# A change to a kernel

A Trainium2 kernel in raw Bass. Each change is traced through the code before it is run; then its result is given, and at the end why.

## The inputs

From the reference program:

~~~python
kernel_name = 'mk_seq_postln_d1_jaxref_r8_a51fd0'
~~~

The reference program's inputs, by name, type and shape:

~~~text
L0_attn_x: float32 [4, 1024, 128]
L0_attn_w_aq: float32 [128, 8, 128]
L0_attn_w_ak: float32 [128, 8, 128]
L0_attn_w_av: float32 [128, 8, 128]
L0_attn_w_ao: float32 [8, 128, 128]
L0_ffn_w1_w: float32 [512, 128]
L0_ffn_w1_s: float32 [512]
L0_ffn_w2_w: float32 [512, 128]
L0_ffn_w2_s: float32 [512]
L0_ffn_h1_w: float32 [512, 512]
L0_ffn_h1_s: float32 [512]
L0_ffn_h2_w: float32 [512, 512]
L0_ffn_h2_s: float32 [512]
L0_ffn_w3_w: float32 [128, 512]
L0_ffn_w3_s: float32 [128]
~~~

## The kernel

This version passes the check below. Parts that the changes do not touch are left out, as marked.

~~~python
from contextlib import ExitStack
import concourse.bass as bass
import numpy as np
# ... lines 4 to 9 stand in the diff
B, T, M = 4, 1024, 128
H, D = 8, 128
HID = 512
P = 128
BANK = 512
HEADS = B * H
PAIRS = HEADS // 2
NI = T // P
CHUNKS = T // BANK
TOKENS = B * T
BLOCKS = TOKENS // P
HT = HID // P
# ... lines 22 to 44 stand in the diff
            return ctx.enter_context(nc.semaphore(name))
# ... lines 46 to 64 stand in the diff
    pvo = pre.enter_context(nc.psum_tensor("pvo", [P, 2 * BANK], F32))
# ... lines 66 to 72 stand in the diff
            sp.dma_start(raw_w[:, 2], w_vT).then_inc(vo_loaded, 16)
            sp.dma_start(raw_w[:, 3], w_o).then_inc(vo_loaded, 16)
            sp.dma_start(raw_w[:, 0], w_q).then_inc(qk_loaded, 16)
            sp.dma_start(raw_w[:, 1], w_k).then_inc(qk_loaded, 16)
# ... lines 77 to 86 stand in the diff
            nc.gpsimd.memset(rT[:], 0.0)
        @block.scalar
        def _(act):
            for b in range(B):
                act.dma_start(raw_x[:, b], xT[:, b * T:(b + 1) * T]).then_inc(x_loaded[b], 16)
            act.wait_ge(warm_zero, 1)
            nc.scalar.activation(warm[:], warm[:], ACT.Exp)
# ... lines 94 to 106 stand in the diff
        @block.tensor
        def _(pe):
            pe.wait_ge(vo_loaded, 32)
            for h in range(H):
                last = nc.tensor.matmul(pvo[:, h * P:(h + 1) * P], raw_w[:, 2, h * P:(h + 1) * P],
                                        raw_w[:, 3, h * P:(h + 1) * P], start=True, stop=True)
            last.then_inc(vo_ready, 1)
        @block.vector
        def _(dve):
            def x_low_part(b):
                dve.wait_ge(x_high, b + 1)
                nc.vector.tensor_tensor(x_parts[:, b, 1], raw_x[:, b], x_parts[:, b, 0].bitcast(F32),
# ... lines 119 to 146 stand in the diff
    neg_max = sb("neg_max", [P, 2 * NI])
    row_sum = sb("row_sum", [P, 2 * NI])
    inv_sum = sb("inv_sum", [P, 2 * NI])
    score_ps = ctx.enter_context(nc.psum_tensor("score_ps", [P, 2, 2 * BANK], F32))
    ring_ps = ctx.enter_context(nc.psum_tensor("ring_ps", [P, RING_BANKS, BANK], F32))
    pv_ps = ctx.enter_context(nc.psum_tensor("pv_ps", [P, BANK], F32))
    scores_ready = (sem("scores_ready"), NI)
    max_ready = (sem("max_ready"), NI)
    exp_done = (sem("exp_done"), NI)
    inv_ready = (sem("inv_ready"), NI)
    probs_ready = (sem("probs_ready"), NI)
# ... lines 158 to 177 stand in the diff
        return head[0], head[1] + by
    def parity(head):
        return head[1] % 2
    def exists(head):
        n = number(head)
        return not isinstance(n, int) or 0 <= n < HEADS
    def wait_for(eng, signal, head, nth):
# ... lines 185 to 190 stand in the diff
    def earlier(head, nth, by, each):
        return step_on(head, (nth - by) // each), (nth - by) % each
    def run_pairs(eng, pair_body):
        pair_body(0)
        with eng.Fori(1, PAIRS - 1) as pair:
            pair_body(pair)
        pair_body(PAIRS - 1)
    def steps(pair, body):
# ... lines 199 to 221 stand in the diff
            ins = nc.tensor.matmul(out_ap, left[a], right[b], start=first and i == 0, stop=last and i == 2)
        return ins
    with nc.Block() as block:
# ... lines 225 to 258 stand in the diff
                wait_for(pe, rope_low, head, 1 if ib < 4 else 3)
                wait_for(pe, exp_done, *earlier(head, ib, 2, NI))
                q, k = ([qk[:, parity(head), which, part] for part in range(2)] for which in range(2))
                width = (ib + 1) * P
                for c0 in range(0, width, BANK):
                    cols = slice(c0, min(c0 + BANK, width))
                    dst = score_ps[:, ib % 2, cols]
                    left = [a[:, ib * P:(ib + 1) * P] for a in q]
# ... lines 267 to 273 stand in the diff
                last.then_inc(scores_ready[0], 1)
            def transpose_probs(head, ib):
# ... lines 276 to 312 stand in the diff
                    last.then_inc(pv_done[0], 1)
            def step(head, s):
                ahead = step_on(head, (s + 2) // NI)
# ... lines 316 to 329 stand in the diff
            attend((PAIRS - 1, 1), 1, range(8))
        @block.scalar
        def _(act):
            def exponentiate(head, ib):
                n = parity(head) * NI + ib
                wait_for(act, max_ready, head, ib)
                old_head, old = earlier(head, ib, 4, NI)
                wait_for(act, t_filled, old_head, FIRST_FILL[old] + FILLS_OF[old] - 1)
                width = (ib + 1) * P
                nc.scalar.activation(probs[:, ib % 4, :width], score_ps[:, ib % 2, :width], ACT.Exp,
                                     bias=neg_max[:, n:n + 1], accum_out=row_sum[:, n:n + 1]).then_inc(exp_done[0], 1)
            def transposed_high(head, ib):
                chunk = ib // 4
                if ib % 4 == 0:
                    wait_for(act, pv_done, step_on(head, -1), chunk)
                for f in range(FILLS_OF[ib]):
                    nth = FIRST_FILL[ib] + f
                    n_blocks = min(4, ib + 1 - 4 * f)
# ... lines 348 to 361 stand in the diff
                if j == 0:
# ... lines 363 to 375 stand in the diff
                if exists(ahead):
                    exponentiate(ahead, (s + 1) % NI)
                if exists(nxt) and 3 <= s < 7:
                    roped_high(nxt, s - 3)
# ... lines 380 to 394 stand in the diff
            def negative_max(head, ib):
                n = parity(head) * NI + ib
                wait_for(dve, scores_ready, head, ib)
                nc.vector.tensor_reduce(neg_max[:, n:n + 1], score_ps[:, ib % 2, :(ib + 1) * P], AX.X, ALU.max,
                                        negate=True).then_inc(max_ready[0], 1)
            def inverse_sum(head, ib):
                n = parity(head) * NI + ib
                wait_for(dve, exp_done, head, ib)
                nc.vector.reciprocal(inv_sum[:, n:n + 1], row_sum[:, n:n + 1]).then_inc(inv_ready[0], 1)
            def transposed_low(head, ib):
                chunk = ib // 4
                for f in range(FILLS_OF[ib]):
                    nth = FIRST_FILL[ib] + f
                    n_blocks = min(4, ib + 1 - 4 * f)
                    high, low = (pT[chunk][:, part, 4 * f:4 * f + n_blocks, (ib % 4) * P:(ib % 4 + 1) * P]
# ... lines 410 to 434 stand in the diff
                col = number(head) // H * T + chunk * BANK
                acc = rT[:, bass.ds(col, BANK)] if not isinstance(col, int) else rT[:, col:col + BANK]
                wait_for(dve, pv_done, head, chunk)
                wait_for(dve, pv_added, *earlier(head, chunk, 2, CHUNKS))
# ... lines 439 to 447 stand in the diff
                    add_head(step_on(head, -1), 1)
                if exists(nxt) and 1 <= s < 5:
# ... lines 450 to 473 stand in the diff
        @block.gpsimd
        def _(pool):
            def normalize(head, ib):
                n = parity(head) * NI + ib
                wait_for(pool, inv_ready, head, ib)
                pool.sem_inc(pool_passed, 1)
                p = probs[:, ib % 4, :(ib + 1) * P]
                nc.gpsimd.tensor_scalar(p, p, inv_sum[:, n:n + 1], 1.0, ALU.mult, ALU.mult).then_inc(probs_ready[0], 1)
# ... lines 482 to 489 stand in the diff
                high, low = (qk[:, parity(head), which, part, c * BANK:(c + 1) * BANK] for part in range(2))
                wait_for(pool, rope_high, head, j)
                nc.gpsimd.tensor_tensor(low, roped[:, j % 2], high.bitcast(F32), ALU.subtract).then_inc(rope_low[0], 1)
            def step(head, s):
                nxt = step_on(head, 1)
                ahead = step_on(head, (s + 1) // NI)
                if exists(nxt) and 1 <= s < 5:
                    times_sin(nxt, s - 1)
                if exists(ahead):
                    normalize(ahead, (s + 1) % NI)
                if exists(nxt) and 3 <= s < 7:
                    roped_low(nxt, s - 3)
            first = (0, 0)
# ... lines 503 to 514 stand in the diff
        return where.enter_context(nc.sbuf_tensor(name, shape, dt))
    CH = TOKENS // BANK
    PER = BANK // P
    WCOLS = 2 * HID + 2 * HT * HID + HT * M
    y = sb("y", [P, BLOCKS, M])
    w = sb("w", [P, 2, WCOLS], F32R)
    scales = sb("scales", [P, 4 * HT + 1])
    stats = sb("stats", [P, BLOCKS, 6])
    mean_var = sb("mean_var", [P, BLOCKS, 2])
    rstd = sb("rstd", [P, BLOCKS])
    shift = sb("shift", [P, BLOCKS])
    eps = sb("eps", [P, 1])
    y_loaded, w_loaded, s_loaded, w_high, w_ready = (sem(n) for n in ("y_loaded", "ffn_loaded", "s_loaded", "ffn_high", "ffn_ready"))
    r_turned, r_added, stat_done, aggregated, sqrt_done, norm_ready = (
        sem(n) for n in ("r_turned", "r_added", "stat_done", "aggregated", "sqrt_done", "norm_ready"))
    eps_set = sem("eps_set")
    def w_at(base, part, k, o):
        return w[:, part, base + k + o:base + k + o + P]
    F1, F2, G1, G2, F3 = 0, HID, 2 * HID, 2 * HID + HT * HID, 2 * HID + 2 * HT * HID
    S1, S2, SG1, SG2, S3 = 0, HT, 2 * HT, 3 * HT, 4 * HT
    pre = ExitStack()
    raw = sb("raw", [P, WCOLS], F32, pre)
    turn_ps = pre.enter_context(nc.psum_tensor("turn_ps", [P, 2, BANK], F32))
    with nc.Block() as block:
        @block.sync
        def _(sp):
            sp.dma_start(y[:], x_tok).then_inc(y_loaded, 16)
            for base, src, cols in ((F1, f1, HID), (F2, f2, HID), (G1, g1, HT * HID), (G2, g2, HT * HID), (F3, f3, HT * M)):
                sp.dma_start(raw[:, base:base + cols], src).then_inc(w_loaded, 16)
            sp.dma_start(scales[:], scales_in).then_inc(s_loaded, 16)
        @block.tensor
        def _(pe):
            for c in range(CH):
                if c >= 2:
                    pe.wait_ge(r_added, c - 1)
                for i in range(PER):
                    t0 = c * BANK + i * P
                    last = nc.tensor.transpose(turn_ps[:, c % 2, i * P:(i + 1) * P], rT[:, t0:t0 + P], ident[:])
                last.then_inc(r_turned, 1)
        @block.gpsimd
        def _(pool):
            nc.gpsimd.memset(eps[:], EPS).then_inc(eps_set, 1)
            pool.wait_ge(w_high, 1)
            nc.gpsimd.tensor_tensor(w[:, 1], raw[:], w[:, 0].bitcast(F32), ALU.subtract).then_inc(w_ready, 1)
        @block.vector
        def _(dve):
# ... lines 561 to 569 left out
            for n in range(BLOCKS):
                dve.wait_ge(stat_done, n + 1)
                last = nc.vector.bn_aggr(mean_var[:, n], stats[:, n])
            last.then_inc(aggregated, 1)
# ... lines 574 to 576 left out
            nc.vector.scalar_tensor_tensor(shift[:], mean_var[:, :, 0], -1.0, rstd[:], ALU.mult,
                                           ALU.mult).then_inc(norm_ready, 1)
            dve.wait_ge(s_loaded, 16)
        @block.scalar
        def _(act):
            act.wait_ge(w_loaded, 80)
            nc.scalar.activation(w[:, 0], raw[:], ACT.Copy).then_inc(w_high, 1)
# ... lines 584 to 593 left out
    ps = ctx.enter_context(nc.psum_tensor("ps", [P, 2, HT, BANK], F32))
    y_ready, y_turned, yT_high, yT_low = ((sem(n), 1) for n in ("y_ready", "y_turned", "yT_high", "yT_low"))
    y_ready = (y_ready[0], 1)
    gated_filled, gate_done, value_done, hid_high, hid_low = (sem(n) for n in ("gated_filled", "gate_done", "value_done", "hid_high", "hid_low"))
    layer_filled, gelu_done, out_filled, out_copied, out_turned, y_summed = (
        sem(n) for n in ("layer_filled", "gelu_done", "out_filled", "out_copied", "out_turned", "y_summed"))
    sqrt2, norm2, out_ready, stored = sem("sqrt2"), sem("norm2"), sem("out_ready"), sem("stored")
# ... lines 601 to 603 left out
    with nc.Block() as block:
        @block.tensor
        def _(pe):
            def body(pair):
                for c in range(2):
# ... lines 609 to 611 left out
                    for i in range(PER):
                        last = nc.tensor.transpose(ps[:, c, 0, i * P:(i + 1) * P], y_norm[:, c, i], ident[:])
                    last.then_inc(y_turned[0], 1)
                for c in range(2):
                    pe.wait_ge(yT_low[0], count(pair, 2, c))
                    for o in range(HT):
                        if o >= 2:
                            pe.wait_ge(value_done, count(pair, 2 * HT, c * HT + o - 2))
                        for n, base in enumerate((F1, F2)):
                            for i, (a, b) in enumerate(((0, 0), (0, 1), (1, 0))):
                                last = nc.tensor.matmul(ps[:, c, 2 * (o % 2) + n], w_at(base, a, 0, o * P), yT[:, c, b],
                                                        start=i == 0, stop=i == 2)
                        last.then_inc(gated_filled, 1)
                for layer, base in enumerate((G1, G2)):
                    for c in range(2):
                        if layer == 0:
                            pe.wait_ge(value_done, count(pair, 2 * HT, c * HT + HT - 1))
                        for k in range(HT):
# ... lines 630 to 632 left out
                            for o in range(HT):
                                for i, (a, b) in enumerate(((0, 0), (0, 1), (1, 0))):
                                    last = nc.tensor.matmul(ps[:, c, o], w_at(base, a, k * HID, o * P), hid[:, c, layer, b, k],
                                                            start=k == 0 and i == 0, stop=k == HT - 1 and i == 2)
                                if k == HT - 1:
                                    last.then_inc(layer_filled, 1)
                for c in range(2):
                    pe.wait_ge(gelu_done, count(pair, 4 * HT, (2 + c) * HT + HT - 1))
                    for k in range(HT):
                        pe.wait_ge(hid_low, count(pair, 6 * HT, (4 + c) * HT + k))
                        for i, (a, b) in enumerate(((0, 0), (0, 1), (1, 0))):
                            last = nc.tensor.matmul(ps[:, c, 0], w_at(F3, a, k * M, 0), hid[:, c, 0, b, k],
                                                    start=k == 0 and i == 0, stop=k == HT - 1 and i == 2)
                    last.then_inc(out_filled, 1)
                for c in range(2):
                    pe.wait_ge(out_copied, count(pair, 2, c))
                    for i in range(PER):
                        last = nc.tensor.transpose(ps[:, c, 1, i * P:(i + 1) * P], outT[:, c, i * P:(i + 1) * P], ident[:])
                    last.then_inc(out_turned, 1)
# ... lines 652 to 655 left out
        def _(dve):
            def body(pair):
                first = isinstance(pair, int)
                for c in range(2):
# ... lines 660 to 662 left out
                    for i in range(PER):
                        src, a, b = ((t[:, bass.ds(block0 + i, 1)] if not first else t[:, block0 + i:block0 + i + 1])
                                     for t in (y, rstd, shift))
                        last = nc.vector.tensor_scalar(y_norm[:, c, i], src.rearrange("p o m -> p (o m)"), a, b,
                                                       ALU.mult, ALU.add)
                    last.then_inc(y_ready[0], 1)
                for c in range(2):
                    dve.wait_ge(yT_high[0], count(pair, 2, c))
                    nc.vector.tensor_tensor(yT[:, c, 1], ps[:, c, 0], yT[:, c, 0].bitcast(F32), ALU.subtract).then_inc(yT_low[0], 1)
                def low(layer2, c, o, nth):
                    dve.wait_ge(hid_high, count(pair, 6 * HT, nth))
                    nc.vector.tensor_tensor(hid[:, c, layer2, 1, o], value[:, o % 2], hid[:, c, layer2, 0, o].bitcast(F32),
                                            ALU.subtract).then_inc(hid_low, 1)
                for c in range(2):
                    for o in range(HT):
# ... lines 678 to 681 left out
                        nc.vector.scalar_tensor_tensor(value[:, o % 2], ps[:, c, 2 * (o % 2) + 1], scales[:, S2 + o:S2 + o + 1],
                                                       gate[:, o % 2], ALU.mult, ALU.mult).then_inc(value_done, 1)
# ... lines 684 to 691 left out
                for c in range(2):
                    dve.wait_ge(out_turned, count(pair, 2, c))
                    dst = y[:, bass.ds((2 * pair + c) * PER, PER)] if not first else y[:, c * PER:(c + 1) * PER]
# ... lines 695 to 705 left out
            last.then_inc(aggregated, 1)
# ... lines 707 to 709 left out
            nc.vector.scalar_tensor_tensor(shift[:], mean_var[:, :, 0], -1.0, rstd[:], ALU.mult, ALU.mult).then_inc(norm2, 1)
# ... lines 711 to 715 left out
        def _(act):
            def body(pair):
                first = isinstance(pair, int)
                for c in range(2):
                    act.wait_ge(y_turned[0], count(pair, 2, c))
                    nc.scalar.activation(yT[:, c, 0], ps[:, c, 0], ACT.Copy).then_inc(yT_high[0], 1)
# ... lines 722 to 760 left out
    half = D // 2
# ... lines 762 to 764 left out
    rope = np.stack([np.concatenate([cos, cos]), np.concatenate([-sin, sin])], axis=1).astype(np.float32)
# ... lines 766 to 792 left out
~~~

## The check

Each version is built for the chip and then run in the instruction-level simulator with its race detector on. The run must end, and the outputs must be finite and agree with the reference within bounds. A version can fail by a data race, a semaphore race, a deadlock, NaN or inf, wrong values, a read of memory that it has not written, or a refusal by the build. The simulator fills memory that was never written with NaN and refuses most reads of bytes that still belong to an earlier tile.

## Change 1, to the kernel above

~~~diff
--- before.py
+++ after.py
@@ -4,6 +4,7 @@
 from concourse import mybir
 F32 = mybir.dt.float32
 F32R = mybir.dt.float32r
+BF16 = mybir.dt.bfloat16
 ACT = mybir.ActivationFunctionType
 ALU = mybir.AluOpType
 AX = mybir.AxisListType
@@ -22,23 +23,28 @@
 EPS = 1e-5
 SCORE_SCALE = 1.0 / D
 MASKED = -1e30
-QH, QL, KH, KL, VH, VL = range(6)
+QH, QL, KH, KL = range(4)
 ROPE_TILES = [(0, 0), (1, 0), (0, 1), (1, 1)]
 FILLS_OF = [1 if i < 4 else 2 for i in range(NI)]
 FIRST_FILL = [sum(FILLS_OF[:i]) for i in range(NI)]
 NT = sum(FILLS_OF)
-NPROJ = 6
+NQK, NV = 4, 4
 RING = []
-for _i in range(NI):
-    RING += [("t", FIRST_FILL[_i] + _k) for _k in range(FILLS_OF[_i])]
-    if _i < NPROJ:
-        RING.append(("p", _i))
+for _off in range(2):
+    for _i in range(NI):
+        RING += [("t", _off, FIRST_FILL[_i] + _k) for _k in range(FILLS_OF[_i])]
+        if _i < NQK:
+            RING.append(("qk", _off + 1, _i))
+        elif _off == 0:
+            RING.append(("v", 0, _i - 4))
 RING_BANKS = 3
 assert len(RING) % RING_BANKS == 0
 PV1_PIECES = {1: range(0, 2), 2: range(2, 4), 3: range(4, 8)}
-PV0_PIECES = {5: range(0, 1), 6: range(1, 3), 7: range(3, 4)}
+PV0_PIECES = {6: range(0, 2), 7: range(2, 4)}
 def build(nc, xT, x_tok, w_q, w_k, w_vT, w_o, rope, ident_in, mask_in, f1, f2, g1, g2, f3, scales, out):
     x_split = nc.dram_tensor("x_split", (B, P, 2, T), F32, kind="Internal").ap()
+    qk_split = nc.dram_tensor("qk_split", (H, P, 4, P), F32, kind="Internal").ap()
+    v_split = nc.dram_tensor("v_split", (H // 2, P, 2, 2 * P), F32, kind="Internal").ap()
     ctx = ExitStack()
     with ctx:
         def sem(name):
@@ -46,19 +52,20 @@
         rT = ctx.enter_context(nc.sbuf_tensor("rT", [P, TOKENS], F32))
         ident = ctx.enter_context(nc.sbuf_tensor("ident", [P, P], F32))
         attn = ctx.enter_context(ExitStack())
-        attention(nc, attn, sem, rT, ident, x_split, xT, w_q, w_k, w_vT, w_o, rope, ident_in, mask_in)
+        attention(nc, attn, sem, rT, ident, x_split, qk_split, v_split, xT, w_q, w_k, w_vT, w_o, rope, ident_in, mask_in)
         attn.close()
         feed_forward(nc, ctx, sem, rT, ident, x_tok, f1, f2, g1, g2, f3, scales, out)
-def attention(nc, ctx, sem, rT, ident, x_split, xT, w_q, w_k, w_vT, w_o, rope_in, ident_in, mask_in):
+def attention(nc, ctx, sem, rT, ident, x_split, qk_split, v_split, xT, w_q, w_k, w_vT, w_o, rope_in, ident_in, mask_in):
     def sb(name, shape, dt=F32, where=ctx):
         return where.enter_context(nc.sbuf_tensor(name, shape, dt))
     rope = sb("rope", [P, 2, T])
-    ident_r = sb("ident_r", [P, P], F32R)
-    mask_r = sb("mask_r", [P, P], F32R)
-    w_all = sb("w_all", [P, H, 6, P], F32R)
+    ident_b = sb("ident_b", [P, P], BF16)
+    mask_b = sb("mask_b", [P, P], BF16)
     pre = ExitStack()
     raw_x = sb("raw_x", [P, B, T], F32, pre)
     x_parts = sb("x_parts", [P, B, 2, T], F32R, pre)
+    qk_parts = sb("qk_parts", [P, H, 4, P], F32R, pre)
+    v_parts = sb("v_parts", [P, 2, H * P], F32R, pre)
     raw_w = sb("raw_w", [P, 4, H * P], F32, pre)
     mask_f = sb("mask_f", [P, P], F32, pre)
     warm = sb("warm", [P, 1], F32, pre)
@@ -66,7 +73,7 @@
     qk_loaded, vo_loaded, consts_loaded = sem("qk_loaded"), sem("vo_loaded"), sem("consts_loaded")
     x_loaded = [sem(f"x_loaded{b}") for b in range(B)]
     w_high, x_high, x_low, vo_ready = sem("w_high"), sem("x_high"), sem("x_low"), sem("vo_ready")
-    x_saved, warm_zero = sem("x_saved"), sem("warm_zero")
+    saved, warm_zero, w_low = sem("saved"), sem("warm_zero"), sem("w_low")
     with nc.Block() as block:
         @block.sync
         def _(sp):
@@ -77,10 +84,19 @@
             sp.dma_start(ident[:], ident_in).then_inc(consts_loaded, 16)
             sp.dma_start(mask_f[:], mask_in).then_inc(consts_loaded, 16)
             sp.dma_start(rope[:], rope_in).then_inc(consts_loaded, 16)
-            for b in range(B):
+            def save_x(b):
                 sp.wait_ge(x_low, b + 1)
-                sp.dma_start(x_split[b], x_parts[:, b].bitcast(F32)).then_inc(x_saved, 16)
-            sp.wait_ge(x_saved, 16 * B)
+                sp.dma_start(x_split[b], x_parts[:, b].bitcast(F32)).then_inc(saved, 16)
+            save_x(0)
+            sp.wait_ge(w_low, 1)
+            sp.dma_start(qk_split.rearrange("h p k d -> p h k d"), qk_parts[:].bitcast(F32)).then_inc(saved, 16)
+            sp.wait_ge(w_low, 2)
+            for part in range(2):
+                sp.dma_start(v_split[:, :, part].rearrange("h p d -> p h d"),
+                             v_parts[:, part].bitcast(F32).rearrange("p (h d) -> p h d", d=2 * P)).then_inc(saved, 16)
+            for b in range(1, B):
+                save_x(b)
+            sp.wait_ge(saved, 16 * (B + 3))
         @block.gpsimd
         def _(pool):
             nc.gpsimd.memset(warm[:], 0.0).then_inc(warm_zero, 1)
@@ -94,13 +110,12 @@
             act.wait_ge(x_loaded[0], 16)
             nc.scalar.activation(x_parts[:, 0, 0], raw_x[:, 0], ACT.Copy).then_inc(x_high, 1)
             act.wait_ge(qk_loaded, 32)
-            nc.scalar.activation(w_all[:, :, QH], raw_w[:, 0].rearrange("p (h d) -> p h d", h=H), ACT.Copy,
+            nc.scalar.activation(qk_parts[:, :, QH], raw_w[:, 0].rearrange("p (h d) -> p h d", h=H), ACT.Copy,
                                  scale=SCORE_SCALE).then_inc(w_high, 1)
-            nc.scalar.activation(w_all[:, :, KH], raw_w[:, 1].rearrange("p (h d) -> p h d", h=H),
+            nc.scalar.activation(qk_parts[:, :, KH], raw_w[:, 1].rearrange("p (h d) -> p h d", h=H),
                                  ACT.Copy).then_inc(w_high, 1)
             act.wait_ge(vo_ready, 1)
-            nc.scalar.activation(w_all[:, :, VH], pvo[:].rearrange("p (h d) -> p h d", h=H),
-                                 ACT.Copy).then_inc(w_high, 1)
+            nc.scalar.activation(v_parts[:, 0], pvo[:], ACT.Copy).then_inc(w_high, 1)
             for b in range(1, B):
                 act.wait_ge(x_loaded[b], 16)
                 nc.scalar.activation(x_parts[:, b, 0], raw_x[:, b], ACT.Copy).then_inc(x_high, 1)
@@ -119,28 +134,27 @@
                                         ALU.subtract).then_inc(x_low, 1)
             x_low_part(0)
             dve.wait_ge(w_high, 1)
-            nc.vector.scalar_tensor_tensor(w_all[:, :, QL], raw_w[:, 0].rearrange("p (h d) -> p h d", h=H),
-                                           SCORE_SCALE, w_all[:, :, QH].bitcast(F32), ALU.mult, ALU.subtract)
+            nc.vector.scalar_tensor_tensor(qk_parts[:, :, QL], raw_w[:, 0].rearrange("p (h d) -> p h d", h=H),
+                                           SCORE_SCALE, qk_parts[:, :, QH].bitcast(F32), ALU.mult, ALU.subtract)
             dve.wait_ge(w_high, 2)
-            nc.vector.tensor_tensor(w_all[:, :, KL], raw_w[:, 1].rearrange("p (h d) -> p h d", h=H),
-                                    w_all[:, :, KH].bitcast(F32), ALU.subtract)
+            nc.vector.tensor_tensor(qk_parts[:, :, KL], raw_w[:, 1].rearrange("p (h d) -> p h d", h=H),
+                                    qk_parts[:, :, KH].bitcast(F32), ALU.subtract).then_inc(w_low, 1)
             dve.wait_ge(w_high, 3)
-            nc.vector.tensor_tensor(w_all[:, :, VL], pvo[:].rearrange("p (h d) -> p h d", h=H),
-                                    w_all[:, :, VH].bitcast(F32), ALU.subtract)
+            nc.vector.tensor_tensor(v_parts[:, 1], pvo[:], v_parts[:, 0].bitcast(F32), ALU.subtract).then_inc(w_low, 1)
             dve.wait_ge(consts_loaded, 48)
-            nc.vector.tensor_copy(ident_r[:], ident[:])
-            nc.vector.tensor_copy(mask_r[:], mask_f[:])
+            nc.vector.tensor_copy(ident_b[:], ident[:])
+            nc.vector.tensor_copy(mask_b[:], mask_f[:])
             for b in range(1, B):
                 x_low_part(b)
     pre.close()
-    w_stage = sb("w_stage", [P, 2, 6, P], F32R)
-    x_stage = sb("x_stage", [P, 2, T], F32R)
+    w_stage = sb("w_stage", [P, 2, 4, P], F32R)
+    wv_stage = sb("wv_stage", [P, 2, 2 * P], F32R)
+    x_moving = sb("x_moving", [P, 2, 2, T], F32R)
+    x_static = sb("x_static", [P, 2, T], F32R)
     qk = sb("qk", [P, 2, 2, 2, T], F32R)
-    vals = sb("vals", [P, 2, 2, NI, P], F32R)
+    vals = sb("vals", [P, 2, NI, 2, P], F32R)
     proj = sb("proj", [P, 2, BANK])
     swapped = sb("swapped", [P, 2, BANK])
-    by_cos = sb("by_cos", [P, 2, BANK])
-    by_sin = sb("by_sin", [P, 2, BANK])
     roped = sb("roped", [P, 2, BANK])
     probs = sb("probs", [P, 4, T])
     pT = [sb("pT0", [P, 2, 4, BANK], F32R), sb("pT1", [P, 2, 8, BANK], F32R)]
@@ -158,20 +172,22 @@
     t_filled = (sem("t_filled"), NT)
     t_high = (sem("t_high"), NT)
     t_low = (sem("t_low"), NT)
-    projected = (sem("projected"), NPROJ)
+    qk_projected = (sem("qk_projected"), NQK)
     proj_copied = (sem("proj_copied"), 4)
     cos_done = (sem("cos_done"), 4)
     sin_done = (sem("sin_done"), 4)
     rope_done = (sem("rope_done"), 4)
     rope_high = (sem("rope_high"), 4)
     rope_low = (sem("rope_low"), 4)
-    v_high = (sem("v_high"), CHUNKS)
-    v_low = (sem("v_low"), CHUNKS)
+    v_projected = (sem("v_projected"), NV)
+    v_high = (sem("v_high"), NV)
+    v_low = (sem("v_low"), NV)
     pv_done = (sem("pv_done"), CHUNKS)
     pv_added = (sem("pv_added"), CHUNKS)
     swap_done = [(sem("swap_done0"), 64), (sem("swap_done1"), 64)]
     w_staged = [(sem("w_staged0"), 16), (sem("w_staged1"), 16)]
-    x_staged, pool_passed, sp_passed = sem("x_staged"), sem("pool_passed"), sem("sp_passed")
+    wv_staged, x_moved, x_fixed = sem("wv_staged"), sem("x_moved"), sem("x_fixed")
+    pool_passed, sp_passed = sem("pool_passed"), sem("sp_passed")
     def number(head):
         return 2 * head[0] + head[1]
     def step_on(head, by):
@@ -185,6 +201,9 @@
         semaphore, each = signal
         if exists(head):
             eng.wait_ge(semaphore, each * number(head) + nth + 1)
+    def wait_for_pair(eng, signal, pair, nth):
+        if not isinstance(pair, int) or pair >= 0:
+            eng.wait_ge(signal[0], signal[1] * pair + nth + 1)
     def wait_for_swap(eng, head, tile):
         if exists(head):
             eng.wait_ge(swap_done[tile % 2][0], 64 * number(head) + 32 * (tile // 2 + 1))
@@ -199,23 +218,23 @@
         for off in range(2):
             for s in range(NI):
                 body((pair, off), s)
-    def bank_of(kind, nth):
-        return RING.index((kind, nth)) % RING_BANKS
-    def wait_ring_bank(pe, kind, nth, head):
-        at = RING.index((kind, nth))
-        prev_head, prev = earlier(head, at, RING_BANKS, len(RING))
-        if number(head) == -1 if isinstance(number(head), int) else False:
-            while exists(step_on(prev_head, 1)) and RING[prev][0] == "t":
-                prev_head, prev = earlier(prev_head, prev, RING_BANKS, len(RING))
-            if number(prev_head) < -1:
+    def bank_of(*entry):
+        return RING.index(entry) % RING_BANKS
+    def wait_ring_bank(pe, pair, *entry):
+        at, back = RING.index(entry), pair
+        while True:
+            at -= RING_BANKS
+            if at < 0:
+                at, back = at + len(RING), back - 1
+            kind, off, nth = RING[at]
+            if isinstance(back, int) and back < -1:
                 return
-        user, n = RING[prev]
-        if user == "t":
-            wait_for(pe, t_low, prev_head, n)
-        elif n < 4:
-            wait_for(pe, proj_copied, step_on(prev_head, 1), n)
-        else:
-            wait_for(pe, v_low, step_on(prev_head, 1), n - 4)
+            if kind == "v" and not (isinstance(back, int) and back < 0):
+                return wait_for_pair(pe, v_low, back, nth)
+            if kind == "t" and exists((back, off)):
+                return wait_for(pe, t_low, (back, off), nth)
+            if kind == "qk" and exists((back, off)):
+                return wait_for(pe, proj_copied, (back, off), nth)
     def split_products(out_ap, left, right, first, last):
         terms = ((0, 0), (0, 1), (1, 0))
         for i, (a, b) in enumerate(terms):
@@ -225,34 +244,46 @@
         @block.sync
         def _(sp):
             def stage_x(b):
-                if not isinstance(b, int) or b > 0:
-                    sp.wait_ge(projected[0], NPROJ * H * b)
-                sp.dma_start(x_stage[:].bitcast(F32), x_split[b] if isinstance(b, int) else x_split[bass.ds(b, 1)].rearrange(
-                    "o p a t -> p (o a) t")).then_inc(x_staged, 16)
-                sp.wait_ge(x_staged, 16 * b + 16)
+                half = b % 2 if isinstance(b, int) else sp.snap(b % 2)
+                src = x_split[b] if isinstance(b, int) else x_split[bass.ds(b, 1)].rearrange("o p a t -> p (o a) t")
+                dst = x_moving[:, half] if isinstance(b, int) else x_moving[:, bass.ds(half, 1)].rearrange(
+                    "p o a t -> p (o a) t")
+                if not isinstance(b, int):
+                    sp.wait_ge(qk_projected[0], NQK * H * (b - 1))
+                sp.dma_start(dst.bitcast(F32), src).then_inc(x_moved, 16)
+                if not isinstance(b, int):
+                    sp.wait_ge(v_projected[0], NV * H // 2 * b)
+                sp.dma_start(x_static[:].bitcast(F32), src).then_inc(x_fixed, 16)
+                sp.wait_ge(x_moved, 16 * b + 16)
+                sp.wait_ge(x_fixed, 16 * b + 16)
                 sp.sem_inc(sp_passed, 1)
-            def stage_head(b, hp, q):
-                head = (4 * b + hp, q)
-                src = w_all[:, 2 * hp + q] if isinstance(hp, int) else w_all[:, bass.ds(sp.snap(2 * hp + q), 1)].rearrange(
-                    "p o k d -> p (o k) d")
-                wait_for(sp, projected, step_on(head, -2), NPROJ - 1)
-                sp.dma_start(w_stage[:, q].bitcast(F32), src.bitcast(F32)).then_inc(w_staged[q][0], 16)
-                for j in range(4):
-                    wait_for(sp, proj_copied, head, j)
-                    for lo, hi in ((0, 64), (64, 0)):
-                        sp.dma_start(swapped[lo:lo + 64, j % 2], proj[hi:hi + 64, j % 2]).then_inc(
-                            swap_done[j % 2][0], 16)
+            def stage_pair(b, hp):
+                pair = 4 * b + hp
+                dynamic = not isinstance(hp, int)
+                for q in range(2):
+                    head = (pair, q)
+                    src = qk_split[bass.ds(sp.snap(2 * hp + q), 1)].rearrange("o p k d -> p (o k) d") if dynamic else \
+                        qk_split[2 * hp + q]
+                    wait_for(sp, qk_projected, step_on(head, -2), NQK - 1)
+                    sp.dma_start(w_stage[:, q].bitcast(F32), src).then_inc(w_staged[q][0], 16)
+                    if q == 0:
+                        src = v_split[bass.ds(sp.snap(hp + 0), 1)].rearrange("o p k d -> p (o k) d") if dynamic else \
+                            v_split[hp]
+                        wait_for_pair(sp, v_projected, pair - 1, NV - 1)
+                        sp.dma_start(wv_stage[:].bitcast(F32), src).then_inc(wv_staged, 16)
+                    for j in range(NQK):
+                        wait_for(sp, proj_copied, head, j)
+                        for lo, hi in ((0, 64), (64, 0)):
+                            sp.dma_start(swapped[lo:lo + 64, j % 2], proj[hi:hi + 64, j % 2]).then_inc(
+                                swap_done[j % 2][0], 16)
             stage_x(0)
-            for q in range(2):
-                stage_head(0, 0, q)
+            stage_pair(0, 0)
             with sp.Fori(1, H // 2) as hp:
-                for q in range(2):
-                    stage_head(0, hp, q)
+                stage_pair(0, hp)
             with sp.Fori(1, B) as b:
                 stage_x(b)
                 with sp.Fori(0, H // 2) as hp:
-                    for q in range(2):
-                        stage_head(b, hp, q)
+                    stage_pair(b, hp)
         @block.tensor
         def _(pe):
             def scores(head, ib):
@@ -267,7 +298,7 @@
                     right = [a[:, cols] for a in k]
                     nc.tensor.matmul(dst, left[0], right[0], start=True, stop=False)
                     if cols.stop == width:
-                        nc.tensor.matmul(score_ps[:, ib % 2, width - P:width], ident_r[:], mask_r[:],
+                        nc.tensor.matmul(score_ps[:, ib % 2, width - P:width], ident_b[:], mask_b[:],
                                          start=False, stop=False)
                     nc.tensor.matmul(dst, left[0], right[1], start=False, stop=False)
                     last = nc.tensor.matmul(dst, left[1], right[0], start=False, stop=True)
@@ -276,37 +307,47 @@
                 wait_for(pe, probs_ready, head, ib)
                 for f in range(FILLS_OF[ib]):
                     nth = FIRST_FILL[ib] + f
-                    wait_ring_bank(pe, "t", nth, head)
+                    wait_ring_bank(pe, head[0], "t", head[1], nth)
                     for jb in range(4 * f, min(4 * f + 4, ib + 1)):
-                        last = nc.tensor.transpose(ring_ps[:, bank_of("t", nth), (jb % 4) * P:(jb % 4 + 1) * P],
+                        last = nc.tensor.transpose(ring_ps[:, bank_of("t", head[1], nth), (jb % 4) * P:(jb % 4 + 1) * P],
                                                    probs[:, ib % 4, jb * P:(jb + 1) * P], ident[:])
                     last.then_inc(t_filled[0], 1)
-            def project(running, nth):
+            def project_qk(running, nth):
                 head = step_on(running, 1)
                 if nth == 0:
                     pe.wait_ge(w_staged[parity(head)][0], 16 * (head[0] + head[1] // 2) + 16)
-                wait_ring_bank(pe, "p", nth, running)
+                wait_ring_bank(pe, running[0], "qk", head[1], nth)
                 w = w_stage[:, parity(head)]
-                bank = bank_of("p", nth)
-                if nth < 4:
-                    which, c = ROPE_TILES[nth]
-                    last = split_products(ring_ps[:, bank], (w[:, QH + 2 * which], w[:, QL + 2 * which]),
-                                          [x_stage[:, part, c * BANK:(c + 1) * BANK] for part in range(2)], True, True)
+                bank = bank_of("qk", head[1], nth)
+                which, c = ROPE_TILES[nth]
+                batch_parity = number(head) // H % 2
+                if isinstance(batch_parity, int):
+                    x = x_moving[:, batch_parity].rearrange("p a t -> p (a t)")
+                    x = [x[:, part * T + c * BANK:part * T + (c + 1) * BANK] for part in range(2)]
                 else:
-                    for i in range(4):
-                        t0 = (nth - 4) * BANK + i * P
-                        last = split_products(ring_ps[:, bank, i * P:(i + 1) * P],
-                                              [x_stage[:, part, t0:t0 + P] for part in range(2)],
-                                              (w[:, VH], w[:, VL]), True, True)
-                last.then_inc(projected[0], 1)
+                    x = x_moving[:].rearrange("p b a t -> p (b a t)")
+                    x = [x[:, bass.ds(batch_parity * (2 * T) + (part * T + c * BANK), BANK)] for part in range(2)]
+                split_products(ring_ps[:, bank], (w[:, QH + 2 * which], w[:, QL + 2 * which]), x,
+                               True, True).then_inc(qk_projected[0], 1)
+            def project_v(pair, nth):
+                if nth == 0:
+                    pe.wait_ge(wv_staged, 16 * pair + 16)
+                wait_ring_bank(pe, pair, "v", 0, nth)
+                for i in range(2):
+                    t0 = (2 * nth + i) * P
+                    last = split_products(ring_ps[:, bank_of("v", 0, nth), i * 2 * P:(i + 1) * 2 * P],
+                                          [x_static[:, part, t0:t0 + P] for part in range(2)],
+                                          (wv_stage[:, 0], wv_stage[:, 1]), True, True)
+                last.then_inc(v_projected[0], 1)
             def attend(head, chunk, key_blocks):
                 if key_blocks[0] == 0:
                     wait_for(pe, t_low, head, NT - 1 if chunk else 3)
-                    wait_for(pe, v_low, head, CHUNKS - 1)
+                    pair = head[0] + head[1] // 2
+                    wait_for_pair(pe, v_low, pair, NV - 1 if chunk else 1)
                     wait_for(pe, pv_added, *earlier(head, chunk, 1, CHUNKS))
                 for jb in key_blocks:
                     i0 = max(0, jb * P - chunk * BANK)
-                    last = split_products(pv_ps[:, i0:], [vals[:, parity(head), part, jb] for part in range(2)],
+                    last = split_products(pv_ps[:, i0:], [vals[:, part, jb, parity(head)] for part in range(2)],
                                           [pT[chunk][:, part, jb, i0:] for part in range(2)],
                                           jb == 0, jb == 4 * chunk + 3)
                 if key_blocks[-1] == 4 * chunk + 3:
@@ -316,14 +357,16 @@
                 if exists(ahead):
                     scores(ahead, (s + 2) % NI)
                 transpose_probs(head, s)
-                if s < NPROJ and exists(step_on(head, 1)):
-                    project(head, s)
+                if s < NQK and exists(step_on(head, 1)):
+                    project_qk(head, s)
+                if s >= NQK and head[1] == 0:
+                    project_v(head[0], s - NQK)
                 if s in PV1_PIECES and exists(step_on(head, -1)):
                     attend(step_on(head, -1), 1, PV1_PIECES[s])
                 if s in PV0_PIECES:
                     attend(head, 0, PV0_PIECES[s])
-            for nth in range(NPROJ):
-                project((0, -1), nth)
+            for nth in range(NQK):
+                project_qk((-1, 1), nth)
             scores((0, 0), 0)
             scores((0, 0), 1)
             run_pairs(pe, lambda pair: steps(pair, step))
@@ -348,14 +391,14 @@
                     wait_for(act, t_filled, head, nth)
                     nc.scalar.activation(
                         pT[chunk][:, 0, 4 * f:4 * f + n_blocks, (ib % 4) * P:(ib % 4 + 1) * P],
-                        ring_ps[:, bank_of("t", nth), :n_blocks * P].rearrange("p (j i) -> p j i", i=P),
+                        ring_ps[:, bank_of("t", head[1], nth), :n_blocks * P].rearrange("p (j i) -> p j i", i=P),
                         ACT.Copy).then_inc(t_high[0], 1)
             def copy_projected(head, j):
-                wait_for(act, projected, head, j)
+                wait_for(act, qk_projected, head, j)
                 old_head, old = earlier(head, j, 2, 4)
                 wait_for(act, cos_done, old_head, old)
-                wait_for(act, sin_done, old_head, old)
-                nc.scalar.activation(proj[:, j % 2], ring_ps[:, bank_of("p", j)], ACT.Copy).then_inc(proj_copied[0], 1)
+                wait_for(act, rope_done, old_head, old)
+                nc.scalar.activation(proj[:, j % 2], ring_ps[:, bank_of("qk", 2 if parity(head) == 0 else 1, j)], ACT.Copy).then_inc(proj_copied[0], 1)
             def roped_high(head, j):
                 which, c = ROPE_TILES[j]
                 wait_for(act, rope_done, head, j)
@@ -363,13 +406,12 @@
                     wait_for(act, scores_ready, step_on(head, -2), NI - 1)
                 nc.scalar.activation(qk[:, parity(head), which, 0, c * BANK:(c + 1) * BANK], roped[:, j % 2],
                                      ACT.Copy).then_inc(rope_high[0], 1)
-            def values_high(head, c):
-                wait_for(act, projected, head, 4 + c)
-                if c == 0:
-                    wait_for(act, pv_done, step_on(head, -2), 1)
-                nc.scalar.activation(vals[:, parity(head), 0, 4 * c:4 * c + 4],
-                                     ring_ps[:, bank_of("p", 4 + c)].rearrange("p (j m) -> p j m", m=P),
-                                     ACT.Copy).then_inc(v_high[0], 1)
+            def values_high(pair, nth):
+                wait_for_pair(act, v_projected, pair, nth)
+                if nth == 0:
+                    wait_for(act, pv_done, (pair, -1), 1)
+                nc.scalar.activation(vals[:, 0, 2 * nth:2 * nth + 2].rearrange("p j q m -> p (j q m)"),
+                                     ring_ps[:, bank_of("v", 0, nth)], ACT.Copy).then_inc(v_high[0], 1)
             def step(head, s):
                 nxt = step_on(head, 1)
                 ahead = step_on(head, (s + 1) // NI)
@@ -380,15 +422,17 @@
                 transposed_high(head, s)
                 if exists(nxt) and s < 4:
                     copy_projected(nxt, s)
-                if exists(nxt) and 4 <= s < 6:
-                    values_high(nxt, s - 4)
+                if s >= 4 and head[1] == 0:
+                    values_high(head[0], s - 4)
+            first = (0, 0)
             for j in range(4):
-                copy_projected((0, 0), j)
-            for c in range(CHUNKS):
-                values_high((0, 0), c)
-            for j in range(4):
-                roped_high((0, 0), j)
-            exponentiate((0, 0), 0)
+                copy_projected(first, j)
+                if j == 2:
+                    roped_high(first, 0)
+                    roped_high(first, 1)
+            exponentiate(first, 0)
+            roped_high(first, 2)
+            roped_high(first, 3)
             run_pairs(act, lambda pair: steps(pair, step))
         @block.vector
         def _(dve):
@@ -410,25 +454,24 @@
                                  for part in range(2))
                     wait_for(dve, t_high, head, nth)
                     nc.vector.tensor_tensor(
-                        low, ring_ps[:, bank_of("t", nth), :n_blocks * P].rearrange("p (j i) -> p j i", i=P),
+                        low, ring_ps[:, bank_of("t", head[1], nth), :n_blocks * P].rearrange("p (j i) -> p j i", i=P),
                         high.bitcast(F32), ALU.subtract).then_inc(t_low[0], 1)
             def times_cos(head, j):
                 c = ROPE_TILES[j][1]
                 wait_for(dve, proj_copied, head, j)
-                wait_for(dve, rope_done, *earlier(head, j, 2, 4))
-                nc.vector.tensor_tensor(by_cos[:, j % 2], proj[:, j % 2], rope[:, 0, c * BANK:(c + 1) * BANK],
+                wait_for(dve, rope_low, *earlier(head, j, 2, 4))
+                nc.vector.tensor_tensor(roped[:, j % 2], proj[:, j % 2], rope[:, 0, c * BANK:(c + 1) * BANK],
                                         ALU.mult).then_inc(cos_done[0], 1)
             def add_rope(head, j):
                 wait_for(dve, cos_done, head, j)
                 wait_for(dve, sin_done, head, j)
-                wait_for(dve, rope_low, *earlier(head, j, 2, 4))
-                nc.vector.tensor_tensor(roped[:, j % 2], by_cos[:, j % 2], by_sin[:, j % 2],
+                nc.vector.tensor_tensor(roped[:, j % 2], roped[:, j % 2], swapped[:, j % 2],
                                         ALU.add).then_inc(rope_done[0], 1)
-            def values_low(head, c):
-                high, low = (vals[:, parity(head), part, 4 * c:4 * c + 4] for part in range(2))
-                wait_for(dve, v_high, head, c)
-                nc.vector.tensor_tensor(low, ring_ps[:, bank_of("p", 4 + c)].rearrange("p (j m) -> p j m", m=P),
-                                        high.bitcast(F32), ALU.subtract).then_inc(v_low[0], 1)
+            def values_low(pair, nth):
+                high, low = (vals[:, part, 2 * nth:2 * nth + 2].rearrange("p j q m -> p (j q m)") for part in range(2))
+                wait_for_pair(dve, v_high, pair, nth)
+                nc.vector.tensor_tensor(low, ring_ps[:, bank_of("v", 0, nth)], high.bitcast(F32),
+                                        ALU.subtract).then_inc(v_low[0], 1)
             def add_head(head, chunk):
                 if not exists(head):
                     return
@@ -439,9 +482,6 @@
                 nc.vector.tensor_tensor(acc, pv_ps[:], acc, ALU.add).then_inc(pv_added[0], 1)
             def step(head, s):
                 nxt = step_on(head, 1)
-                ahead = step_on(head, (s + 1) // NI)
-                if exists(ahead):
-                    negative_max(ahead, (s + 1) % NI)
                 if s == 0:
                     add_head(step_on(head, -1), 0)
                 if s == 4:
@@ -450,24 +490,25 @@
                     times_cos(nxt, s - 1)
                 if exists(nxt) and 2 <= s < 6:
                     add_rope(nxt, s - 2)
-                if exists(ahead):
-                    inverse_sum(ahead, (s + 1) % NI)
+                if exists(step_on(head, (s + 1) // NI)):
+                    inverse_sum(step_on(head, (s + 1) // NI), (s + 1) % NI)
+                if exists(step_on(head, (s + 2) // NI)):
+                    negative_max(step_on(head, (s + 2) // NI), (s + 2) % NI)
                 transposed_low(head, s)
-                if exists(nxt) and 4 <= s < 6:
-                    values_low(nxt, s - 4)
+                if s >= 4 and head[1] == 0:
+                    values_low(head[0], s - 4)
             first = (0, 0)
             times_cos(first, 0)
             times_cos(first, 1)
             add_rope(first, 0)
+            add_rope(first, 1)
             times_cos(first, 2)
-            add_rope(first, 1)
             times_cos(first, 3)
-            values_low(first, 0)
-            values_low(first, 1)
+            negative_max(first, 0)
+            inverse_sum(first, 0)
+            negative_max(first, 1)
             add_rope(first, 2)
             add_rope(first, 3)
-            negative_max(first, 0)
-            inverse_sum(first, 0)
             run_pairs(dve, lambda pair: steps(pair, step))
             add_head((PAIRS - 1, 1), 0)
             add_head((PAIRS - 1, 1), 1)
@@ -482,8 +523,7 @@
             def times_sin(head, j):
                 c = ROPE_TILES[j][1]
                 wait_for_swap(pool, head, j)
-                wait_for(pool, rope_done, *earlier(head, j, 2, 4))
-                nc.gpsimd.tensor_tensor(by_sin[:, j % 2], swapped[:, j % 2], rope[:, 1, c * BANK:(c + 1) * BANK],
+                nc.gpsimd.tensor_tensor(swapped[:, j % 2], swapped[:, j % 2], rope[:, 1, c * BANK:(c + 1) * BANK],
                                         ALU.mult).then_inc(sin_done[0], 1)
             def roped_low(head, j):
                 which, c = ROPE_TILES[j]
@@ -503,12 +543,12 @@
             times_sin(first, 0)
             times_sin(first, 1)
             roped_low(first, 0)
+            roped_low(first, 1)
             times_sin(first, 2)
-            roped_low(first, 1)
             times_sin(first, 3)
+            normalize(first, 0)
             roped_low(first, 2)
             roped_low(first, 3)
-            normalize(first, 0)
             run_pairs(pool, lambda pair: steps(pair, step))
 def feed_forward(nc, ctx, sem, rT, ident, x_tok, f1, f2, g1, g2, f3, scales_in, out):
     def sb(name, shape, dt=F32, where=ctx):
~~~

### Trace

1. The diff, hunk by hunk:
- Constants: `BF16` is added, QK parts become 4, `NQK, NV = 4, 4`, `RING` covers a whole pair, `PV0_PIECES` becomes `{6, 7}`.
- DRAM: `qk_split` and `v_split` are added.
- Setup: `ident_b`, `mask_b`, `qk_parts`, `v_parts`, and semaphores `saved` and `w_low`.
- SP saves x and the weights in a new order; ACT and DVE fill the new parts.
- Attention SBUF: `wv_stage`, `x_moving`, `x_static`, regrouped `vals`; `by_cos` and `by_sin` are gone.
- Semaphores: `qk_projected`, `v_projected` (4 per pair), `v_high`/`v_low` (4 per pair), `wv_staged`, `x_moved`, `x_fixed`.
- `wait_for_pair` and a new `wait_ring_bank`.
- SP: `stage_x`, `stage_pair`.
- PE: bf16 mask matmul, `project_qk`, `project_v`, `attend`, `step`.
- ACT: `copy_projected` waits for `rope_done`; `values_high` is per pair; prologue reordered.
- DVE: `times_cos` writes `roped` and waits for `rope_low`; `add_rope` works in place; `negative_max` moves to s+2; prologue reordered.
- Pool: `times_sin` works in place on `swapped`; prologue reordered. The Pool `step` is not in any hunk.

2. Ring size. Each head has 4 + 8 = 12 transposed fills, so a pair has 24, plus 8 qk and 4 v entries: 36, and 36 % 3 = 0. The assertion holds. `copy_projected` for head parity 0 uses `("qk", 2, j)`, which `project_qk((-1, 1), nth)` also looks up through `head[1]`: `step_on` must yield a second component of 2. The start of `step_on` is left out, but the printed return `head[0], head[1] + by` gives (-1, 2), which matches the entry.

3. Space. The attention phase holds, per partition: rT 16384, ident 512, rope 8192, two bf16 constants 512, w_stage 4096, wv_stage 2048, x_moving 16384, x_static 8192, qk 32768, vals 16384, proj/swapped/roped 12288, probs 16384, pT 49152. The total is 183296 bytes plus small statistics, well under about 208 KiB. PSUM is 4 + 3 + 1 = 8 banks.

4. Setup handshakes. `w_low` reaches 1 after the DVE `KL` write. The `QL` write precedes it on the same in-order engine. SP saves `qk_parts` after 1 and `v_parts` after 2. `saved` collects x 4, qk 1, v 2 = 7 increments of 16, and the final wait is `16 * (B + 3)` = 112. The count agrees.

5. The mask operand. `ident_b` and `mask_b` are both bf16, the output is fp32 PSUM, and the matmul has `start=False` after a start that covers the same columns. A bf16 -1e30 is finite and still drives exp to zero. Nothing fails here.

6. Staging. `x_moving` half b % 2 is refilled after `NQK * H * (b - 1)` projections; at b = 2 that is 32, all of batch 0. `x_static` waits for `NV * H // 2 * b` = 16b, all v work of earlier batches. The last v of pair 4b-1 comes at off 0, step 7, and SP then has all of off 1 before head 8b needs x. No cycle appears.

7. Buffer reuse in the rope. DMA writes `swapped[j % 2]` after `proj_copied(j)`. `copy_projected(j)` waited for `rope_done(j-2)`, and `add_rope` is the last reader of `swapped`. `proj` is free once `cos_done` and `rope_done` (through `sin_done` and the swap) are in. `times_cos(j)` overwrites `roped[j % 2]` after `rope_low(j-2)`, which itself follows `rope_high`. The data are protected. The remaining question is whether that moved wait can always be met.

8. Prologue. DVE runs cos0, cos1, add0, add1, then cos2, which needs `rope_low` 1. ACT runs copies 0, 1, 2, then roped_high 0 and 1. Pool runs sin0, sin1, low0, low1. No normalize stands ahead of low0, so cos2 and cos3 pass. ACT copy 3 comes before `exponentiate(first, 0)`. PE scores 0 needs only `rope_low` ≥ 2. DVE then makes max 0, inverse 0, max 1, add2, add3. The prologue ends with `rope_low` = 4 and `inv_ready` = 1.

9. First loop trip, head (0,0), nxt (0,1), number 1.
- s = 0: DVE `inverse_sum(…, 1)` makes `inv_ready` 2; Pool normalizes 1.
- s = 1: DVE `times_cos(nxt, 0)` uses `earlier(head, 0, 2, 4)` = previous head, tile 2: `rope_low` ≥ 3, met. Then inverse 2 makes `inv_ready` 3.
- s = 2: `times_cos(nxt, 1)` needs `rope_low` ≥ 4, met. `add_rope(nxt, 0)` needs `sin_done(nxt, 0)`, issued by Pool at s = 1. Inverse 3 makes `inv_ready` 4.
- s = 3: `times_cos(nxt, 2)` uses `earlier(head, 2, 2, 4)` = the same head, tile 0. The wait is `rope_low` ≥ 4·1 + 0 + 1 = 5, while the count is 4.

10. Who supplies the fifth `rope_low`? Only `roped_low(nxt, 0)`. In the Pool step it is guarded by `3 <= s < 7` with `s - 3`, so it is issued at s = 3. Before it, in the same step, stands `normalize(ahead, (s + 1) % NI)`, that is `normalize((0,0), 4)`, whose wait is `wait_for(pool, inv_ready, head, ib)`: `inv_ready` ≥ 5. Pool takes its queue in order and its waits block what follows.

11. Who supplies the fifth `inv_ready`? Only `inverse_sum((0,0), 4)`. The DVE step issues it at s = 3 through `inverse_sum(step_on(head, (s + 1) // NI), (s + 1) % NI)`, placed after `times_cos(nxt, s - 1)`. At the moment of the `times_cos` wait the count is 4. DVE waits for Pool's `roped_low(nxt, 0)`, Pool waits for DVE's `inverse_sum` 4, and each instruction lies behind the other's wait.

12. Could another order break the cycle? The old code put `rope_low` of tile j-2 in `add_rope(j)`, one step later at s = 4, after inverse 4 had been issued at s = 3. Its `times_cos` waited only for `rope_done`. The changed wait is one step too early for the unchanged Pool step. ACT does not help: roped_high 0 at s = 3 can run, since max 4 was made at s = 2, yet Pool still sits before its `roped_low`. The cycle does not depend on timing.

13. Remaining places. `project_v` at s = 4..7 feeds `values_low` at s = 4..7. `attend` of chunk 0 at s = 6 needs `v_low` nth 1, from s = 5, so that ordering is sound. The dynamic `batch_parity` slice is reached only in later batches.

14. Weighing. Space, counts and buffer protection hold, and no race was found ahead of the stop. The cycle of steps 9 to 11 is met in the first head, on every schedule. The forecast is a hang between DVE at `times_cos((0,1), 2)` and Pool at `normalize((0,0), 4)`.

Verdict before the run: it deadlocks (chance of passing: 3 in 100).

### Result

The version deadlocked.

~~~text
DeadlockException: Deadlock detected!
simulate(): machine quiescent with 7 timeline(s) still parked — deadlock:
  Core 0: DVE waits for PL, PL waits for DVE.
  The program has branches, so an instruction said to be still to come may never run.
  Core 0: DVE is stuck at I-2459 (TensorTensor, kernel.py:463): rope_low (Sem128) is 4 and must be >= 5. PL I-3169 (TensorTensor, kernel.py:532) would add 1, but comes 2 instructions after I-3166, where PL is stuck; 19 more instructions would add to it.
  Core 0: PL is stuck at I-3166 (EventSemaphore, just before kernel.py:522): inv_ready (Sem117) is 4 and must be >= 5. DVE I-2464 (Reciprocal, kernel.py:447) would add 1, but comes 3 instructions after I-2459, where DVE is stuck; 43 more instructions would add to it.
  Core 0: SP is stuck at I-177 (DMACopy, kernel.py:277): proj_copied (Sem123) is 7 and must be >= 8. ACT I-1827 (Activation, kernel.py:401) would add 1, but ACT is stuck at it; 16 more instructions would add to it.
  Core 0: PE is stuck at I-504 (EventSemaphore, just before kernel.py:312): probs_ready (Sem118) is 4 and must be >= 5. PL I-3167 (TensorScalarPtr, kernel.py:522) would add 1, but comes 1 instruction after I-3166, where PL is stuck; 43 more instructions would add to it.
  Core 0: ACT is stuck at I-1827 (Activation, kernel.py:401): rope_done (Sem126) is 5 and must be >= 6. DVE I-2462 (TensorTensor, kernel.py:468) would add 1, but comes 2 instructions after I-2459, where DVE is stuck; 18 more instructions would add to it.
~~~

## Trying a fix

Steps 9 to 11 found this: DVE at `rope_low` 4 of 5 is `times_cos` of tile 2 of head (0,1), Pool at `inv_ready` 4 of 5 is `normalize` of block 4. A repair must issue `inverse_sum` ahead of `times_cos` in the DVE step; the moved `rope_low` wait stays, since it protects `roped`.

~~~diff
--- before.py
+++ after.py
@@ -487,10 +487,10 @@
                 if s == 4:
                     add_head(step_on(head, -1), 1)
+                if exists(step_on(head, (s + 1) // NI)):
+                    inverse_sum(step_on(head, (s + 1) // NI), (s + 1) % NI)
                 if exists(nxt) and 1 <= s < 5:
                     times_cos(nxt, s - 1)
                 if exists(nxt) and 2 <= s < 6:
                     add_rope(nxt, s - 2)
-                if exists(step_on(head, (s + 1) // NI)):
-                    inverse_sum(step_on(head, (s + 1) // NI), (s + 1) % NI)
                 if exists(step_on(head, (s + 2) // NI)):
                     negative_max(step_on(head, (s + 2) // NI), (s + 2) % NI)
~~~

At s = 3 `inverse_sum` needs only `exp_done` of block 4, whose maximum DVE made at s = 2, so Pool passes `normalize` and reaches `roped_low` of tile 0. At s = 4 tile 1 follows the same path. Counts and space stay unchanged. The remaining risk is a fault hidden in later heads: ring waits, the `x_moving` halves, or a race in the values path. The printed waits there appear ordered, so a pass is likely. Chance of passing: 87 in 100.

The patched version passed the check.

The pass confirms that issuing `inverse_sum` ahead of `times_cos` opens the cycle, and that the later heads get through; the patched version was not run on a chip. It cures the fault and keeps the whole change, but puts the rope work of a step behind `exp_done`. "A repair must issue" is too strong: `roped_low` ahead of `normalize` in the Pool step would also break this cycle (not run).

## Why change 1 failed

Two in-order queues deadlock when each holds the increment that the other waits for behind its own wait; the code's queue order and the message both show this. Before the change `times_cos` wrote `by_cos`, and the wait for the reuse of `roped` stood in `add_rope`, one step later, after the inverse that Pool needs. A chip would hang too (not run), since the Trainium skill's page on debugging hangs names unsatisfiable waits as a cause.

The trace in hindsight. The verdict was right, and steps 9 to 11 decided it.

Step 12 is false in "Its `times_cos` waited only for `rope_done`": it also waited for `proj_copied`. Step 13 is false in "reached only in later batches": `Fori(1, PAIRS - 1)` makes the pair symbolic from pair 1, which belongs to batch 0, so the dynamic slice is used there. Step 6 is false in "SP then has all of off 1 before head 8b needs x": `project_qk` for head 8b runs at steps 0 to 3 of off 1 of pair 4b-1 and reads `x_moving` there. There is still no cycle, because the last `project_v` that SP waits for stands earlier in the PE queue. None of these touches the cycle.

Step 2 is false in "The start of `step_on` is left out": the diff's context ends with `def step_on(head, by):`, and the return printed after it is the whole body. The failing run stopped during head (0,0), so it tests nothing later. The patched version's pass shows that the ring order, staging and dynamic slice of steps 2, 6 and 13 get through the check.

To carry over. When a change moves a wait to an earlier instruction, as removing an intermediate buffer does here, count that wait at its new place in each engine's step order, and check that the supplier is not queued behind a wait that, directly or through other engines, needs something the waiting engine issues later.
